# A change to a kernel

A Trainium2 kernel in Tile for eight cores. Each change is traced through the code before it is run; then its result is given, and at the end why.

## The inputs

From the reference program:

~~~python
kernel_name = 'mk_adaln_ffn_d2_seqx_r8_6ee376'
~~~

The reference program's inputs, by name, type and shape, before any split over the cores:

~~~text
x: bfloat16 [32, 128, 128]
fside_BxS_0: bfloat16 [32, 128]
cond_1024: bfloat16 [32, 128]
L0_cond_coeffs: bfloat16 [3, 3, 3]
L0_ffn_Wg: bfloat16 [128, 8]
L0_ffn_bg: bfloat16 [8]
L0_ffn_W1: bfloat16 [8, 128, 256]
L0_ffn_b1: bfloat16 [8, 256]
L0_ffn_W2: bfloat16 [8, 256, 128]
L0_ffn_b2: bfloat16 [8, 128]
L1_cond_Wx: bfloat16 [128, 128]
L1_cond_Wh: bfloat16 [128, 128]
L1_cond_b: bfloat16 [128]
L1_ffn_ln_scale: bfloat16 [128]
L1_ffn_ln_bias: bfloat16 [128]
L1_ffn_gate_w: bfloat16 [8, 128]
L1_ffn_Wg: bfloat16 [8, 128, 256]
L1_ffn_Wu: bfloat16 [8, 128, 256]
L1_ffn_Wd: bfloat16 [8, 256, 128]
L1_ffn_sWg: bfloat16 [128, 256]
L1_ffn_sWu: bfloat16 [128, 256]
L1_ffn_sWd: bfloat16 [256, 128]
~~~

## The kernel

This version passes the check below.

~~~python
import numpy as np
import ml_dtypes
from concourse import mybir
F32 = mybir.dt.float32
BF = mybir.dt.bfloat16
FP16 = mybir.dt.float16
AF = mybir.ActivationFunctionType
OP = mybir.AluOpType
AX = mybir.AxisListType
E = 8
D = 128
NB = 32
W = 2 * NB
SWEEPS = 5
POOL_E = (1, 4)
def input_shard_spec():
    b = ("core_a", "core_b", "hbm")
    return {
        "x": (b, None, None),
        "fside_BxS_0": (b, None),
        "cond_1024": (b, None),
    }
def _bc(ap, n):
    return ap.unsqueeze(len(ap.shape)).to_broadcast(list(ap.shape) + [n])
def _top2_gates(nc, pool, pre, lg, inv_t, eps, gt):
    v = nc.vector
    t3 = lambda n: pool.tile([128, 2, E], F32, name=pre + n)
    t2 = lambda n: pool.tile([128, 2], F32, name=pre + n)
    z, s2, rd = t2("z"), t2("s2"), t2("rd")
    mx, d, th, sel, den, ex, es = (t3(n) for n in "mx d th sel den ex es".split())
    for r in range(2):
        v.max(out=mx[:, r, :], in_=lg[:, r, :])
    yield
    v.tensor_tensor(d[:], lg, _bc(mx[:, :, 0], E), OP.subtract)
    nc.scalar.activation(th[:], d[:], AF.Tanh, scale=0.5 * inv_t)
    yield
    v.tensor_tensor(sel[:], lg, _bc(mx[:, :, 1], E), OP.is_ge)
    yield
    v.tensor_scalar(den[:], th[:], -1.0, 1.0, OP.mult, OP.add)
    yield
    v.reciprocal(den[:], den[:])
    yield
    v.scalar_tensor_tensor(ex[:], th[:], 1.0, den[:], OP.add, OP.mult)
    yield
    v.tensor_tensor(es[:], ex[:], sel[:], OP.mult)
    yield
    v.tensor_reduce(z[:], ex[:], AX.X, OP.add)
    v.tensor_reduce(s2[:], es[:], AX.X, OP.add)
    yield
    v.scalar_tensor_tensor(rd[:], z[:], float(eps), s2[:], OP.mult, OP.add)
    yield
    v.reciprocal(rd[:], rd[:])
    yield
    v.tensor_tensor(gt, es[:], _bc(rd[:], E), OP.mult)
    yield
def kernel(tc, ins, outs):
    nc = tc.nc
    out = outs[0]
    v, s, pe, g = nc.vector, nc.scalar, nc.tensor, nc.gpsimd
    const_np = np.zeros((128, 140), np.float32)
    const_np[:, :128] = np.eye(128)
    for n in range(4):
        for a in range(3):
            for b in range(3):
                r = n * 9 + a * 3 + b
                const_np[r, 128:132] = (a >= 1, a == 0, a == 2, a != 2)
                const_np[r, 132:136] = (b >= 1, b == 0, b == 2, b != 2)
                const_np[r, 136 + n] = 1
    const_d = nc.inline_tensor(const_np.astype(ml_dtypes.bfloat16), "constbf")
    with tc.sbuf_pool(name="const", bufs=1) as cp, tc.sbuf_pool(name="work", bufs=1) as wp, \
            tc.sbuf_pool(name="rot", bufs=3) as rp, tc.psum_pool(name="ps", bufs=1) as pp:
        def A(shape=(128, 512), dt=F32, name="pA"):
            return pp.tile(list(shape), dt, name=name, tag="A", bufs=5)
        s.preload_act_table(AF.Gelu)
        f, c = ins["fside_BxS_0"], ins["cond_1024"]
        FC = [cp.tile([36, 128], BF, name=f"FC{i}") for i in range(2)]
        nc.sync.dma_start(out=FC[1][:], in_=c[:, :].unsqueeze(1).to_broadcast([4, 9, 128]))
        CT = cp.tile([128, 140], BF, name="CT")
        nc.scalar.dma_start(out=CT[:], in_=const_d[:])
        nc.sync.dma_start(out=FC[0][:], in_=f[:, :].unsqueeze(1).to_broadcast([4, 9, 128]))
        I = CT[:, 0:128]
        mk = CT[0:36, 128:140]
        cf = cp.tile([36, 3], BF, name="cf")
        nc.gpsimd.dma_start(
            out=cf[:], in_=ins["L0_cond_coeffs"][:, :, :].rearrange("a b c -> (a b) c").unsqueeze(0).to_broadcast([4, 9, 3])
        )
        X = []
        for h in range(2):
            xt = cp.tile([128, 2, D], BF, name=f"X{h}")
            nc.scalar.dma_start(
                out=xt[:], in_=ins["x"][2 * h:2 * h + 2, :, :].flatten().rearrange("(p r d) -> p r d", p=128, r=2)
            )
            X.append(xt)
        W1 = cp.tile([128, E, 256], BF, name="W1")
        W2 = cp.tile([128, E, 2, D], BF, name="W2")
        w1v = ins["L0_ffn_W1"][:, :, :].rearrange("e d h -> d e h")
        w2v = ins["L0_ffn_W2"][:, :, :].rearrange("e (p c) d -> p e c d", c=2)
        b1r = cp.tile([8, 256], BF, name="b1r")
        b2r = cp.tile([8, D], BF, name="b2r")
        nc.sync.dma_start(out=b1r[:], in_=ins["L0_ffn_b1"][:, :])
        nc.sync.dma_start(out=W1[:, 0:4, :], in_=w1v[:, 0:4, :])
        nc.sync.dma_start(out=W2[:, 0:4], in_=w2v[:, 0:4])
        Wx = cp.tile([128, 128], BF, name="Wx")
        Wh = cp.tile([128, 128], BF, name="Wh")
        nc.sync.dma_start(out=Wx[:], in_=ins["L1_cond_Wx"][:, :])
        nc.sync.dma_start(out=Wh[:], in_=ins["L1_cond_Wh"][:, :])
        nc.sync.dma_start(out=W1[:, 4:8, :], in_=w1v[:, 4:8, :])
        nc.sync.dma_start(out=W2[:, 4:8], in_=w2v[:, 4:8])
        nc.sync.dma_start(out=b2r[:], in_=ins["L0_ffn_b2"][:, :])
        Wg0 = cp.tile([128, E], BF, name="Wg0")
        nc.gpsimd.dma_start(out=Wg0[:], in_=ins["L0_ffn_Wg"][:, :])
        dz = cp.tile([128, 512], BF, name="dz")
        v.memset(dz[:], 0.0)
        bgp = cp.tile([128, 2, E], BF, name="bgp")
        v.memset(bgp[:], 0.0)
        nc.gpsimd.dma_start(out=bgp[0:1, :, :], in_=ins["L0_ffn_bg"][:].unsqueeze(0).to_broadcast([2, E]).unsqueeze(0))
        bpad = cp.tile([128, 128], BF, name="bpad")
        v.memset(bpad[:], 0.0)
        nc.gpsimd.dma_start(out=bpad[0:1, :], in_=ins["L1_cond_b"][:].unsqueeze(0))
        hc4 = cp.tile([4, 128], BF, name="hc4")
        nc.gpsimd.dma_start(out=hc4[:], in_=c[:, :])
        Wg = cp.tile([128, 9, 256], BF, name="Wg")
        Wu = cp.tile([128, 9, 256], BF, name="Wu")
        Wd = cp.tile([128, 9, 2, D], BF, name="Wd")
        gwr = cp.tile([8, 128], BF, name="gwr")
        nc.gpsimd.dma_start(out=gwr[:], in_=ins["L1_ffn_gate_w"][:, :])
        lnr = cp.tile([2, 128], BF, name="lnr")
        nc.gpsimd.dma_start(out=lnr[0:1, :], in_=ins["L1_ffn_ln_scale"][:].unsqueeze(0))
        nc.gpsimd.dma_start(out=lnr[1:2, :], in_=ins["L1_ffn_ln_bias"][:].unsqueeze(0))
        nc.gpsimd.dma_start(out=Wg[:, 8, :], in_=ins["L1_ffn_sWg"][:, :])
        nc.gpsimd.dma_start(out=Wu[:, 8, :], in_=ins["L1_ffn_sWu"][:, :])
        nc.gpsimd.dma_start(out=Wd[:, 8], in_=ins["L1_ffn_sWd"][:, :].rearrange("(p c) d -> p c d", c=2))
        nc.gpsimd.dma_start(out=Wg[:, 0:8, :], in_=ins["L1_ffn_Wg"][:, :, :].rearrange("e d h -> d e h"))
        nc.gpsimd.dma_start(out=Wu[:, 0:8, :], in_=ins["L1_ffn_Wu"][:, :, :].rearrange("e d h -> d e h"))
        nc.gpsimd.dma_start(out=Wd[:, 0:8], in_=ins["L1_ffn_Wd"][:, :, :].rearrange("e (p c) d -> p e c d", c=2))
        e0 = cp.tile([128, 128], BF, name="e0")
        v.memset(e0[:], 0.0)
        v.memset(e0[0:1, :], 1.0)
        ones16 = cp.tile([128, 256], BF, name="ones16")
        v.memset(ones16[:], 1.0)
        one1 = cp.tile([128, 1], FP16, name="one1")
        v.memset(one1[:], 1.0)
        mh = cp.tile([128, 2], F32, name="mh")
        g.memset(mh[:], -0.5)
        m128 = cp.tile([128, 128], F32, name="m128")
        g.memset(m128[:], 1.0 / 128)
        F36 = cp.tile([36, 3, 128], BF, name="F36")
        G36 = cp.tile([36, 2, 256], BF, name="G36")
        b1T = cp.tile([128, 2, 8], F32, name="b1T")
        h0T = cp.tile([128, 4], FP16, name="h0T")
        class Half:
            pass
        a, b = Half(), Half()
        for h, z in enumerate((a, b)):
            z.h = h
            z.xT = cp.tile([128, 256], BF, name=f"xT{h}")
            z.dW = cp.tile([128, 256], BF, name=f"dW{h}")
            z.gt0 = cp.tile([128, 2, E], F32, name=f"gtA{h}")
            z.gt1 = cp.tile([128, 2, E], F32, name=f"gtB{h}")
            z.yT = cp.tile([128, 256], BF, name=f"yT{h}")
            z.xp = cp.tile([128, 256], FP16, name=f"xp{h}")
            z.H = cp.tile([128, 256], FP16, name=f"H{h}")
            z.ends = [cp.tile([128, 2, NB + 1], FP16, name=f"end{h}{i}") for i in range(2)]
            z.mine = cp.tile([128, 2, D], BF, name=f"mine{h}")
            z.pend = []
        y1 = [wp.tile([36, 128], BF, name=f"y1{i}") for i in range(2)]
        y2 = [wp.tile([36, 128], BF, name=f"y2{i}") for i in range(2)]
        def warm(n):
            wz = A(name="wz")
            for _ in range(n):
                pe.matmul(wz[:], dz[:, 0:128], dz[:], start=True, stop=True)
        def powers():
            mf = wp.tile([36, 12], F32, name="mf")
            v.tensor_copy(mf[:], mk)
            s.activation(y1[0][:], FC[0][:], AF.Identity, scale=mf[:, 0:1], bias=mf[:, 1:2])
            s.activation(y2[0][:], FC[0][:], AF.Identity, scale=mf[:, 2:3], bias=mf[:, 3:4])
            v.tensor_scalar(y1[1][:], FC[1][:], mf[:, 4:5], mf[:, 5:6], OP.mult, OP.add)
            v.tensor_scalar(y2[1][:], FC[1][:], mf[:, 6:7], mf[:, 7:8], OP.mult, OP.add)
            gtab(0)
            gtab(1)
            for i in (2, 1, 0):
                v.scalar_tensor_tensor(F36[:, i, :], y1[0][:], cf[:, i:i + 1], y2[0][:], OP.mult, OP.mult)
        def gtab(n):
            gv = G36[:, n // 2].rearrange("p (c n q) -> p n c q", c=2, n=2)[:, n % 2]
            v.scalar_tensor_tensor(gv, y1[1][:].rearrange("p (q c) -> p c q", c=2), mk[:, 8 + n:9 + n],
                                   y2[1][:].rearrange("p (q c) -> p c q", c=2), OP.mult, OP.mult)
        def transp(z):
            wps = A((128, 256), BF, name="wps")
            for r in range(2):
                pe.transpose(wps[:, r * 128:(r + 1) * 128], X[z.h][:, r, :], I)
            s.copy(z.xT[:], wps[:])
        def cond(z):
            h = z.h
            P01 = pp.tile([128, 2, 256], F32, name="P01", tag="r", bufs=2)
            P2 = A((128, 256), name="P2") if h == 0 else pp.tile([128, 512], F32, name="P2", tag="r", bufs=2)[:, 0:256]
            for i in (2, 1, 0):
                pe.matmul(P2[:] if i == 2 else P01[:, i, :], F36[:, i, :], G36[:, h, :], start=True, stop=True)
            yield
            ta = wp.tile([128, 256], F32, name=f"ta{h}")
            v.tensor_tensor(ta[:], z.xT[:], P2[:], OP.mult)
            yield
            v.tensor_tensor(ta[:], ta[:], P01[:, 1, :], OP.add)
            yield
            v.tensor_tensor(ta[:], ta[:], z.xT[:], OP.mult)
            yield
            v.tensor_tensor(z.dW[:], ta[:], P01[:, 0, :], OP.add)
            yield
        def router0(z):
            h = z.h
            lp = A((128, 2, E), name="lp")
            pe.matmul(lp[:].rearrange("p r e -> p (r e)"), e0[:], bgp[:].rearrange("p r e -> p (r e)"), start=True,
                      stop=False, skip_group_check=True)
            for r in range(2):
                pe.matmul(lp[:, r, :], z.dW[:, r * 128:(r + 1) * 128], Wg0[:], start=False, stop=r == 1,
                          skip_group_check=True)
            lg = wp.tile([128, 2, E], F32, name=f"lg{h}")
            v.tensor_copy(lg[:], lp[:])
            yield
            yield from _top2_gates(nc, wp, f"a{h}", lg[:], 1.0 / 5.0, 1e-9, z.gt0[:])
            z.gb = wp.tile([128, 2, E], BF, name=f"gb0{h}")
            v.tensor_copy(z.gb[:], z.gt0[:])
            yield
        def gates_t(z):
            gTp = A((8, 256), name="gTp")
            for r in range(2):
                pe.matmul(gTp[:, r * 128:(r + 1) * 128], z.gb[:, r, :], I, start=True, stop=True)
            z.gT = wp.tile([8, 256], BF, name=f"gT{z.h}")
            v.tensor_copy(z.gT[:], gTp[:])
        def up0(z, e):
            z.u = A((128, 2, 256), name="u")
            z.hh = rp.tile([128, 2, 256], BF, name="h0", tag="h0")
            for cc in range(2):
                pe.matmul(z.u[:, cc, :], W1[:, e, cc::2], z.dW[:], start=True, stop=True)
        def gelu0(z, e, cc):
            s.activation(z.hh[:, cc, :], z.u[:, cc, :], AF.Gelu, bias=b1T[:, cc, e:e + 1])
        def down0(z, e, hh):
            if e % 2 == 0:
                z.oe = A((128, 2, 2, D), name="oe")
            for r in range(2):
                for cc in range(2):
                    pe.matmul(z.oe[:, e % 2, r, :], hh[:, cc, r * 128:(r + 1) * 128], W2[:, e, cc, :],
                              start=cc == 0, stop=cc == 1)
        def prod0(z, e, k=None):
            if k != 1:
                z.pr = rp.tile([128, 2, 2, D], BF, name="pr", tag="pr")
            if k is None:
                gv_ = z.gt0[:, :, e:e + 2].rearrange("p r e -> p e r")
                v.tensor_tensor(z.pr[:], z.oe[:], _bc(gv_, D), OP.mult)
            else:
                v.tensor_tensor(z.pr[:, k], z.oe[:, k], _bc(z.gt0[:, :, e + k], D), OP.mult)
        def accum0(z, pr, e, ks=(0, 1)):
            for k in ks:
                for r in range(2):
                    pe.matmul(z.yp[:, r * 128:(r + 1) * 128], pr[:, k, r, :], I, start=e + k + r == 0, stop=False,
                              skip_group_check=True)
        def experts0(z):
            z.yp = pp.tile([128, 256], F32, name="yp", tag="acc", bufs=1)
            up0(z, 0)
            cur = (z.u, z.hh)
            pend, prev = {}, None
            for e in range(E):
                z.u, z.hh = cur
                gelu0(z, e, 0)
                yield
                gelu0(z, e, 1)
                if e + 1 < E:
                    up0(z, e + 1)
                    nxt = (z.u, z.hh)
                if e:
                    down0(z, e - 1, prev)
                if e == 6:
                    gates_t(z)
                if e in (5, 7):
                    accum0(z, pend.pop(e - 5), e - 5)
                if e and e % 2 == 0:
                    prod0(z, e - 2)
                    pend[e - 2] = z.pr
                prev = cur[1]
                cur = nxt
                if e == E - 1:
                    prod0(z, 6, 0)
                    pe.matmul(z.yp[:], b2r[:], z.gT[:], start=False, stop=False, skip_group_check=True)
                    xp = A((128, 256), name="xp")
                    pe.matmul(xp[:], Wx[:], z.xT[:], start=True, stop=False)
                    pe.matmul(xp[:], bpad[:], ones16[:], start=False, stop=False)
                    z.ps = sweep_bank(z, False)
                yield
            accum0(z, pend.pop(4), 4)
            down0(z, E - 1, prev)
            prod0(z, 6, 1)
            accum0(z, z.pr, 6, (0,))
            yield
            accum0(z, z.pr, 6, (1,))
            v.tensor_copy(z.yT[:], z.yp[:])
            yield
            yv = classes(z.yT)
            for ch in range(2):
                pe.matmul(z.ps[:, 2 * ch:2 * ch + 2], Wx[:], yv[:, ch], start=False, stop=False, skip_group_check=True)
            yield
            pe.matmul(xp[:], Wx[:], z.yT[:], start=False, stop=True)
            v.tensor_scalar(z.xp[:], xp[:], 60000.0, -60000.0, OP.min, OP.max)
            yield
        def classes(tile_):
            return tile_[:].rearrange("p (c n q ch) -> p ch c n q", c=2, n=2, ch=2)
        def step_bank():
            return pp.tile([128, 8, 2, NB], F32, name="step", tag="r", bufs=2)
        def sweep_bank(z, stop):
            ps = step_bank()
            xv = classes(z.xT)
            for ch in range(2):
                pe.matmul(ps[:, 2 * ch:2 * ch + 2], Wx[:], xv[:, ch], start=ch == 0, stop=False, skip_group_check=True)
            pe.matmul(ps[:, 0:4], bpad[:], ones16[:], start=False, stop=stop, skip_group_check=True)
            return ps
        def cls(ap, k):
            return ap.rearrange("p (c n q ch) -> p c ch n q", c=2, n=2, ch=2)[:, k % 2, k // 2]
        def steps(z, ps, prev, last, end):
            for k in range(4):
                if prev is not None:
                    pe.matmul(ps[:, k], Wh[:], prev, start=False, stop=True, skip_group_check=True)
                if last:
                    dst = cls(z.H[:], k)
                elif k == 3:
                    dst = end[:, :, 1:1 + NB]
                else:
                    st = rp.tile([128, 2, NB], FP16, name="st", tag=f"st{z.h}")
                    dst = st[:]
                s.activation(dst, ps[:, k], AF.Tanh)
                prev = dst
                yield
        def guess(z):
            for i in range(2):
                g.tensor_copy(z.ends[i][:, :, 0:1], h0T[:, 2 * z.h:2 * z.h + 2].unsqueeze(2))
            yield from steps(z, sweep_bank(z, True), None, False, z.ends[1])
        def rnn(z):
            for w in range(SWEEPS):
                if w == 0:
                    ps = z.ps
                else:
                    ps = step_bank()
                    xv = classes(z.xp)
                    for ch in range(2):
                        pe.matmul(ps[:, 2 * ch:2 * ch + 2], I, xv[:, ch], start=ch == 0, stop=False,
                                  skip_group_check=True)
                yield from steps(z, ps, z.ends[(w + 1) % 2][:, :, 0:NB], w == SWEEPS - 1, z.ends[w % 2])
        def consts1():
            gwp = A((128, 8), name="gwp")
            pe.matmul(gwp[:], gwr[:], I[0:8, 0:8], start=True, stop=True)
            lnp = A((128, 2), name="lnp")
            pe.matmul(lnp[:], lnr[:], I[0:2, 0:2], start=True, stop=True)
            gw = cp.tile([128, 8], F32, name="gw")
            v.tensor_copy(gw[:], gwp[:])
            ln = cp.tile([128, 2], F32, name="ln")
            v.tensor_copy(ln[:], lnp[:])
            gs = cp.tile([128, 8], F32, name="gs")
            v.tensor_scalar(gs[:], gw[:], ln[:, 0:1], None, OP.mult)
            lnb = cp.tile([128, 128], F32, name="lnb")
            v.tensor_copy(lnb[:], ln[:, 1:2].to_broadcast([128, 128]))
            yield
            mean_p = A((128, 8), name="mean_p")
            pe.matmul(mean_p[:], m128[:], gs[:], start=True, stop=True)
            cb_p = A((128, 8), name="cb_p")
            pe.matmul(cb_p[:], lnb[:], gw[:], start=True, stop=True)
            gc = cp.tile([128, 8], F32, name="gc")
            v.tensor_tensor(gc[:], gs[:], mean_p[:], OP.subtract)
            v.tensor_copy(Rt[:, 0:8], gc[:])
            v.tensor_tensor(Rt[:, 9:17], gc[:], Rt[:, 0:8], OP.subtract)
            v.memset(Rt[:, 8:9], 1.0)
            v.tensor_copy(cb[:], cb_p[:])
            yield
        Rt = cp.tile([128, 17], BF, name="Rt")
        cb = cp.tile([128, 8], F32, name="cb")
        def router1(z):
            h = z.h
            hsq = wp.tile([128, 256], FP16, name=f"hsq{h}")
            v.tensor_tensor(hsq[:], z.H[:], z.H[:], OP.mult)
            rl = A((128, 2, 10), name="rl")
            for r in range(2):
                cs = slice(r * 128, (r + 1) * 128)
                pe.matmul(rl[:, r, 0:9], z.H[:, cs], Rt[:, 0:9], start=r == 0, stop=False, skip_group_check=True)
                pe.matmul(rl[:, r, 0:8], z.H[:, cs], Rt[:, 9:17], start=False, stop=False, skip_group_check=True)
                pe.matmul(rl[:, r, 9:10], hsq[:, cs], one1[:], start=False, stop=r == 1, skip_group_check=True)
            yield
            rs = wp.tile([128, 2, 10], F32, name=f"rs{h}")
            v.tensor_copy(rs[:], rl[:])
            mu2 = wp.tile([128, 2], F32, name=f"mu2{h}")
            v.scalar_tensor_tensor(mu2[:], rs[:, :, 8], -1.0 / 16384, rs[:, :, 8], OP.mult, OP.mult)
            var = wp.tile([128, 2], F32, name=f"var{h}")
            v.scalar_tensor_tensor(var[:], rs[:, :, 9], 1.0 / 128, mu2[:], OP.mult, OP.add)
            v.tensor_scalar(var[:], var[:], 0.0, 1e-5, OP.max, OP.add)
            rstd = wp.tile([128, 2], F32, name=f"rstd{h}")
            g.tensor_tensor(rstd[:], var[:], mh[:], OP.pow)
            yield
            lg = wp.tile([128, 2, E], F32, name=f"lgb{h}")
            v.tensor_tensor(lg[:], rs[:, :, 0:8], _bc(rstd[:], E), OP.mult)
            v.tensor_tensor(lg[:], lg[:], cb[:].unsqueeze(1).to_broadcast([128, 2, E]), OP.add)
            yield
            yield from _top2_gates(nc, wp, f"b{h}", lg[:], 1.0, 1e-5, z.gt1[:])
        ORDERS = [[8] + list(range(8)), list(range(8)) + [8]]
        def g1(z, e):
            z.gp = A((128, 2, 256), name="gp")
            for cc in range(2):
                pe.matmul(z.gp[:, cc, :], Wg[:, e, cc::2], z.H[:], start=True, stop=True)
        def u1(z, e):
            z.up = A((128, 2, 256), name="up")
            for cc in range(2):
                pe.matmul(z.up[:, cc, :], Wu[:, e, cc::2], z.H[:], start=True, stop=True)
        def experts1(z, rt):
            nxt = lambda n: [next(rt, None) for _ in range(n)]
            oe, pend, ts, wait = None, [], {}, []
            ORDER = ORDERS[z.h]
            n = len(ORDER)
            def acc():
                if z.acc is None:
                    z.acc = pp.tile([128, 2, D], F32, name="acc", tag="acc", bufs=1)
                    for r in range(2):
                        pe.matmul(z.acc[:, r, :], z.yT[:, r * 128:(r + 1) * 128], I, start=r == 0, stop=False,
                                  skip_group_check=True)
                return z.acc
            def accum(last):
                p = pend.pop(0)
                accf = acc()[:].rearrange("p r d -> p (r d)")
                for k in range(2):
                    pe.matmul(accf, I, p[:, k].rearrange("p r d -> p (r d)"), start=False, stop=last and k == 1,
                              skip_group_check=True)
            def prods():
                while wait:
                    pe_, po = wait.pop(0)
                    p = rp.tile([128, 2, 2, D], BF, name="pr1", tag="pr")
                    gv_ = z.gt1[:, :, pe_ - 1:pe_ + 1].rearrange("p r e -> p e r")
                    v.tensor_tensor(p[:], po[:], _bc(gv_, D), OP.mult)
                    pend.append(p)
            def down(j):
                nonlocal oe
                e, t = ORDER[j], ts.pop(j)
                if e == 8:
                    for r in range(2):
                        for cc in range(2):
                            pe.matmul(acc()[:, r, :], t[:, cc, r * 128:(r + 1) * 128], Wd[:, e, cc, :],
                                      start=False, stop=j == n - 1 and r + cc == 2, skip_group_check=True)
                    return
                if e % 2 == 0:
                    oe = A((128, 2, 2, D), name="oe1") if z.h == 0 else \
                        pp.tile([128, 2, 2, D], F32, name="oe1", tag="r", bufs=2)
                for r in range(2):
                    for cc in range(2):
                        pe.matmul(oe[:, e % 2, r, :], t[:, cc, r * 128:(r + 1) * 128], Wd[:, e, cc, :],
                                  start=cc == 0, stop=cc == 1)
                if e % 2 == 1:
                    wait.append((e, oe))
            done = 0
            z.acc = None
            g1(z, ORDER[0])
            yield
            next(rt)
            u1(z, ORDER[0])
            yield
            for i in range(n):
                e = ORDER[i]
                gp, up = z.gp, z.up
                sg = rp.tile([128, 2, 256], BF, name="sg", tag="sg")
                ts[i] = rp.tile([128, 2, 256], BF, name="t1", tag="t1", bufs=4)
                s.activation(sg[:], gp[:], AF.Silu)
                if i + 1 < n:
                    g1(z, ORDER[i + 1])
                nxt((1, 1, 3, 3)[i] if i < 4 else 0)
                yield
                if e in POOL_E:
                    us = rp.tile([128, 2, 256], BF, name="us", tag="us")
                    s.copy(us[:], up[:])
                    g.tensor_tensor(ts[i][:], sg[:], us[:], OP.mult)
                else:
                    v.tensor_tensor(ts[i][:], sg[:], up[:], OP.mult)
                nxt((1, 1, 3, 9)[i] if i < 4 else 0)
                if len(pend) > 1:
                    accum(False)
                lag = 2 if i and ORDER[i - 1] in POOL_E else 1
                while done <= i - lag:
                    down(done)
                    done += 1
                if i >= 3:
                    prods()
                if i + 1 < n:
                    u1(z, ORDER[i + 1])
                yield
            if ORDER[-1] == 8:
                prods()
                while pend:
                    accum(False)
                down(done)
            else:
                down(done)
                prods()
                yield
                while pend:
                    accum(len(pend) == 1)
            v.tensor_tensor(z.mine[:], z.acc[:], X[z.h][:], OP.add)
            yield
        def ship(z):
            h = z.h
            every = cp.tile([128, 8, 256], BF, name=f"every{h}")
            with tc.collective(replica_groups=[list(range(8))], shared_outs=[every[:]], sems=1) as cc_:
                (recv,) = cc_.sems
                cc_.remote_dma_broadcast_einops(every[:], z.mine[:].rearrange("p r d -> p (r d)"), remote_sem=recv,
                                                repeat="R p f -> S p R f")
                cc_.wait_inc(recv, 16, acquire=[every[:]])
            ov = out[:, :, :].rearrange("(R h n) t d -> h R (n t d)", R=8, h=2)[h].rearrange("R (p f) -> p R f", p=128)
            nc.sync.dma_start(out=ov, in_=every[:])
        def step(gen, n=1):
            ok = True
            for _ in range(n):
                ok = next(gen, 0) is None
            return ok
        def drain(*gens):
            gens = list(gens)
            while gens:
                gens = [q for q in gens if step(q)]
        ET = mybir.EngineType
        with tc.manual_schedule(engines={ET.PE, ET.Activation, ET.DVE}):
            warm(8)
            powers()
            transp(a)
            gtab(2)
            b1p = A((128, 2, 8), name="b1p")
            for cc in range(2):
                pe.matmul(b1p[:, cc, :], b1r[:, cc::2], I[0:8, 0:8], start=True, stop=True)
            transp(b)
            warm(1)
            ca = cond(a)
            step(ca)
            warm(4)
            cb_ = cond(b)
            step(ca, 1)
            gtab(3)
            drain(ca)
            v.tensor_copy(b1T[:], b1p[:])
            l0a, l0b = experts0(a), experts0(b)
            rt = router0(a)
            step(l0a, 1)
            step(rt, 1)
            step(l0a, 2)
            step(cb_)
            step(rt, 3)
            step(l0a, 1)
            step(cb_)
            drain(rt)
            h0p = A((128, 4), name="h0p")
            pe.matmul(h0p[:], hc4[:], I[0:4, 0:4], start=True, stop=True)
            v.tensor_scalar(h0T[:], h0p[:], 60000.0, -60000.0, OP.min, OP.max)
            step(l0a, 2)
            step(cb_, 1)
            step(l0a, 1)
            ga, gb = guess(a), guess(b)
            while step(ga):
                step(l0a)
                step(cb_)
            drain(cb_)
            rtb = router0(b)
            cs = consts1()
            step(l0a, 4)
            step(l0b, 1)
            step(rtb, 1)
            step(l0a, 1)
            step(l0a, 1)
            step(l0b, 1)
            step(l0a, 1)
            ra, rb = rnn(a), rnn(b)
            step(ra, 1)
            drain(l0a)
            n = 0
            while step(ra):
                step(rtb, 4)
                if not step(l0b):
                    break
                n += 1
                if 3 < n < 12 and n % 2 == 0:
                    step(gb)
                if n in (9, 11):
                    step(cs)
            drain(cs)
            while step(ra):
                step(rb)
            l1a = experts1(a, router1(a))
            while step(l1a):
                if not step(rb):
                    break
            drain(rb)
            l1b = experts1(b, router1(b))
            while step(l1a):
                step(l1b)
            ship(a)
            drain(l1b)
            ship(b)
~~~

## The check

Each version is built for the chip and then run in the instruction-level simulator with its race detector on. The run must end, and the outputs must be finite and agree with the reference within bounds. A version can fail by a data race, a semaphore race, a deadlock, NaN or inf, wrong values, a read of memory that it has not written, or a refusal by the build. The simulator fills memory that was never written with NaN and refuses most reads of bytes that still belong to an earlier tile. Tile gives a tile its slot at its first write; tiles of one tag take their slots in the order in which the code first writes them, while other ready work may be reordered; a deadlock over slots is found when the kernel is built.

## Change 1, to the kernel above

~~~diff
--- before.py
+++ after.py
@@ -257,6 +257,7 @@
             z.yp = pp.tile([128, 256], F32, name="yp", tag="acc", bufs=1)
             up0(z, 0)
             cur = (z.u, z.hh)
+            yield
             pend, prev = {}, None
             for e in range(E):
                 z.u, z.hh = cur
@@ -284,10 +285,14 @@
                     pe.matmul(xp[:], Wx[:], z.xT[:], start=True, stop=False)
                     pe.matmul(xp[:], bpad[:], ones16[:], start=False, stop=False)
                     z.ps = sweep_bank(z, False)
+                    accum0(z, pend.pop(4), 4)
+                    z.tail = (xp, prev)
                 yield
-            accum0(z, pend.pop(4), 4)
+        def tail0(z):
+            xp, prev = z.tail
             down0(z, E - 1, prev)
             prod0(z, 6, 1)
+            yield
             accum0(z, z.pr, 6, (0,))
             yield
             accum0(z, z.pr, 6, (1,))
@@ -304,8 +309,8 @@
             return tile_[:].rearrange("p (c n q ch) -> p ch c n q", c=2, n=2, ch=2)
         def step_bank():
             return pp.tile([128, 8, 2, NB], F32, name="step", tag="r", bufs=2)
-        def sweep_bank(z, stop):
-            ps = step_bank()
+        def sweep_bank(z, stop, ps=None):
+            ps = step_bank() if ps is None else ps
             xv = classes(z.xT)
             for ch in range(2):
                 pe.matmul(ps[:, 2 * ch:2 * ch + 2], Wx[:], xv[:, ch], start=ch == 0, stop=False, skip_group_check=True)
@@ -330,7 +335,7 @@
         def guess(z):
             for i in range(2):
                 g.tensor_copy(z.ends[i][:, :, 0:1], h0T[:, 2 * z.h:2 * z.h + 2].unsqueeze(2))
-            yield from steps(z, sweep_bank(z, True), None, False, z.ends[1])
+            yield from steps(z, sweep_bank(z, True, A((128, 8, 2, NB), name="gs")), None, False, z.ends[1])
         def rnn(z):
             for w in range(SWEEPS):
                 if w == 0:
@@ -535,7 +540,7 @@
             v.tensor_copy(b1T[:], b1p[:])
             l0a, l0b = experts0(a), experts0(b)
             rt = router0(a)
-            step(l0a, 1)
+            step(l0a, 2)
             step(rt, 1)
             step(l0a, 2)
             step(cb_)
@@ -558,25 +563,37 @@
             cs = consts1()
             step(l0a, 4)
             step(l0b, 1)
+            drain(l0a)
+            ta, tb = tail0(a), tail0(b)
+            ra, rb = rnn(a), rnn(b)
+            step(ta)
+            step(l0b, 1)
+            step(ta)
+            step(l0b, 1)
+            step(ta)
             step(rtb, 1)
-            step(l0a, 1)
-            step(l0a, 1)
             step(l0b, 1)
-            step(l0a, 1)
-            ra, rb = rnn(a), rnn(b)
-            step(ra, 1)
-            drain(l0a)
+            step(ta)
+            step(ra)
+            step(ta)
+            step(l0b, 1)
+            step(rtb, 1)
+            step(ra)
+            step(l0b, 1)
+            step(rtb, 1)
             n = 0
             while step(ra):
                 step(rtb, 4)
                 if not step(l0b):
                     break
                 n += 1
-                if 3 < n < 12 and n % 2 == 0:
+                if n in (2, 4, 5, 7):
                     step(gb)
-                if n in (9, 11):
+                if n in (8, 9):
                     step(cs)
             drain(cs)
+            while step(tb):
+                step(ra)
             while step(ra):
                 step(rb)
             l1a = experts1(a, router1(a))
@@ -585,8 +602,10 @@
                     break
             drain(rb)
             l1b = experts1(b, router1(b))
+            step(l1b)
             while step(l1a):
                 step(l1b)
+            step(l1b, 4)
             ship(a)
             drain(l1b)
             ship(b)
~~~

### Trace

1. Hunks in order.
 - `experts0`: a new `yield` after `up0(z, 0)`; touches only step counts.
 - Loop end at `e == E - 1`: adds `accum0(z, pend.pop(4), 4)` and `z.tail = (xp, prev)`; the rest becomes `tail0(z)`, with one more `yield` after `prod0(z, 6, 1)`. Touches `yp` (tag "acc"), `pr`, `oe`, `xp` (tag "A").
 - `sweep_bank`: optional `ps`.
 - `guess`: its bank moves from tag "r" to tag "A" (`gs`).
 - Driver: `step(l0a, 2)` replaces `step(l0a, 1)`.
 - Driver middle: new interleaving of `l0b`, `ta`, `rtb`, `ra`; `gb` at n in (2, 4, 5, 7), `cs` at n in (8, 9).
 - After the loop: `while step(tb): step(ra)`.
 - End: `step(l1b)` before the last `l1a` loop, `step(l1b, 4)` before `ship(a)`.

2. Yield counts. `experts0` now gives 1 + 8·2 = 17 yields. Its step 1 is `up0(z, 0)`. Step 2e+2 is `gelu0(z, e, 0)`. Step 2e+3 is the second half of trip e. `step(l0a, 2)` therefore reaches `gelu0(a, 0, 0)`, where one step ended before. Core a keeps its position; this closes.

3. Does `tail0` receive the right tiles? In trip 7, `prev = cur[1]` runs before `if e == E - 1`, so `z.tail` holds the `hh` of expert 7. `down0(z, 6, ...)` has made `z.oe`, `prod0(z, 6, 0)` has written `z.pr[:, 0]`, and the tail writes `z.oe[:, 1]` and `z.pr[:, 1]` before accumulating. `pend` holds 4 since trip 6. In `yp` the only `start` is e+k+r==0, in `accum0(z, ..., 0)` at trip 5, so the moved `accum0(…, 4)` still adds. Closed.

4. Tag "A", five banks, during `guess(a)`: `gs` is 8·2·32·4 = 2048 bytes, one bank. While it lives, trip 3's second half opens `u` of expert 4 and `oe` for expert 2, then trip 4 opens `u` of expert 5. At most `gs`, two `u` and one `oe` are live, which is four. `gs` ends at its fourth tanh. `ps[:, 0:2]` starts the bank and columns of ch 1 find clear bits and overwrite; the Trainium skill's PSUM page states that a `first_mm` clears the bits of the whole bank on the written quadrants. Closed.

5. `drain(l0a)` in the new place. `l0a` has done trips 0 to 6 and `gelu0(a, 7, 0)`. The drain runs trip 7's second half: `oe`, `xp` and `sweep_bank(z, False)` on tag "r", whose earlier tiles P01 and P2 are already read. With b's first `u`, three "A" banks are live after it. Closed.

6. `rnn(a)` first step against the tail. `step(ta)` runs three times (down/prod, accumulate, accumulate and `yT`), then the fourth adds `Wx·yT` into `z.ps`, then `step(ra)` does the first tanh. `z.ends[1]` comes from `guess(a)`, whose four steps are done. The fifth `step(ta)` writes `z.xp`, which sweep 1 reads later. Closed.

7. Where is `l0b` when `prod0` first reads b's gates? Before the loop, the `step(l0b, 1)` calls are six: after `step(l0a, 4)`; after the first `step(ta)`; after the second; after the first `step(rtb, 1)`; after the fifth `step(ta)`; and after the second `step(ra)`. They are: (1) `up0(b, 0)`; (2) `gelu0(b, 0, 0)`; (3) `gelu0(b, 0, 1)` and `up0(b, 1)`; (4) `gelu0(b, 1, 0)`; (5) `gelu0(b, 1, 1)`, `up0(b, 2)`, `down0(b, 0)`; (6) `gelu0(b, 2, 0)`. The first loop trip makes step 7, the second half of e = 2. It runs `if e and e % 2 == 0: prod0(z, e - 2)`, so `v.tensor_tensor(z.pr[:], z.oe[:], _bc(gv_, D), OP.mult)` reads `z.gt0[:, :, 0:2]` of b.

8. Where is `rtb` by then? The steps of `router0(b)` are: 1 `lp` and `lg`; 2 max; 3 subtract and tanh; 4 `sel`; 5 `den`; 6 reciprocal; 7 `ex`; 8 `es`; 9 the two reduces; 10 `rd`; 11 reciprocal; 12 `v.tensor_tensor(gt, es[:], _bc(rd[:], E), OP.mult)`; 13 `gb`. Before the loop there are three `step(rtb, 1)` calls: steps 1, 2 and 3. The first trip runs `step(rtb, 4)`: steps 4 to 7. Then step 7 of `l0b` reads `gt0`. Its write is step 12, reached in the third trip (trip 2 runs 8 to 11).

9. Does another line write `z.gt0` of b earlier? `z.gt0 = cp.tile([128, 2, E], F32, name=f"gtA{h}")` only names it. No memset touches it, and the only writer is the `gt` argument passed by `router0`. `_top2_gates` for b is called once with `z.gt0[:]`. Core a's tile is `gtA0`, a different tile.

10. Check against the starting code. There, `l0b` had done two steps before the loop (up to `up0(b, 1)`) and `rtb` one. Trips 1, 2, 3 brought `rtb` to 5, 9, 13; trip 4 reached the second half of e = 2. The write at 12 fell in trip 3, one trip before the read. The change advances `l0b` by three gelu halves plus the tail rearrangement and `rtb` by only two steps, so the margin is lost.

11. Can scheduling repair it? The read is traced before the write, so dependency tracking gives it no producer and makes the later write wait for the read. Vector work is also listed in `tc.manual_schedule`, and both the read and the write are on that engine. The read meets bytes never written.

12. Remaining places, briefly. `gb` steps at n 2, 4, 5, 7 complete four steps before `rb` starts. `cs` gets both steps at n 8 and 9. `l0b` has steps 7 to 17 in trips 1 to 11 and stops the loop at trip 12. `ra` has then made 14 of 20 steps; `tb` interleaves five more, and `tb` ends before `rb` starts. b's `z.ps` takes one "r" bank while a's sweeps use the other, each sweep opening after the previous one's last tanh. b's `yp` opens at e = 5, after a's `yT` copy. `step(l1b)` calls only move work ahead of `ship(a)`. No slot cycle appears.

13. Weighing: one certain fault stands, the read of b's `gt0` in `prod0(b, 0)` at the first loop trip, five router steps before its write. The values would be NaN, but the unwritten read itself comes first. The forecast is a failure by a read of memory that was never written.

Verdict before the run: it reads memory that it has not written, or goes out of bounds (chance of passing: 3 in 100).

### Result

The version read memory that it had not written, or went out of bounds.

~~~text
concourse.bass_interp.WorkerFailure: Worker process crashed during simulation: 1 (exit code 1), 2 (exit code 1), 3 (exit code 1), 4 (exit code 1), 5 (exit code 1), 6 (exit code 1), 7 (exit code 1), 8 (exit code 1)
Worker 1 raised RuntimeError: Attempt to read data for sbuf tensor gtA1_186 (id: 49) accessed memory that's uninitialized
(The other workers' errors are in this exception's `raised`, and on stderr.)
~~~

## Trying a fix

Step 7 of the trace found this read and step 8 the late write: `gtA1_186` (id: 49) is b's `z.gt0`. Router step 12 must precede step 7 of `l0b`. Raising the last call before `n = 0` supplies this and keeps the new interleaving.

~~~diff
--- before.py
+++ after.py
@@ -581,5 +581,5 @@
             step(ra)
             step(l0b, 1)
-            step(rtb, 1)
+            step(rtb, 6)
             n = 0
             while step(ra):
~~~

Before the loop `rtb` now makes 1 + 1 + 6 = 8 steps. The first trip's `step(rtb, 4)` reaches step 12, the write of `gt0`, and only then does `l0b` make step 7, which reads it. `gb` follows in trip 2, well before `gates_t`. The moved steps open no PSUM tile. The remaining risk is a fault hidden in the later phases, but a recount finds at most four live "A" banks and two "r" banks. Chance of passing: 91 in 100.

The patched version passed the check.

The run confirms that the read now follows the write and that the rest of the change passes with it; the patched version was not run on a chip. The patch cures the fault. It gives up part of the new spread of b's router: six steps of `rtb` now run in a row before `n = 0`. The first trip's `step(rtb, 4)` could be raised by five instead; that was not run.

## Why change 1 failed

The check forbids reading memory never written, and Tile takes dependencies in code order, so a write traced later only waits for the read. The starting kernel had no explicit guard here: the step counts of the driver alone placed b's gates one loop trip ahead of their first use. On a chip (not run) the products of experts 0 and 1 would use whatever bytes lay there, so it would be harmed too.

The trace in hindsight. The forecast was right. Steps 7 and 8 decided it, with step 9 excluding another writer, and all three hold. Steps 2 and 9 write "core a" where half a is meant: `a` and `b` are two halves of the work of one core. Step 11's dependency claim rests on how Tile tracks accesses, and the result agrees with it. The first failure came in simulation, so the build had found no deadlock over slots, as steps 4, 5 and 12 expected. What those steps say of the values in the banks was not settled by that run, which stopped at the read; the patched version keeps those lines and passed.

To carry over. When a change re-interleaves generators by hand, number the yields of producer and consumer again, added yields included, and check that each tile's first write is traced before its first read, in every half that shares the code.
